# A change to a kernel

A Trainium2 kernel in raw Bass. Each change is traced through the code before it is run; then its result is given, and at the end why.

## The inputs

From the reference program:

~~~python
kernel_name = 'mk_flamingo_gated_d2_seqx_r4_65e72b'
~~~

The reference program's inputs, by name, type and shape:

~~~text
x: float32 [16, 256, 256]
ctx_1024: float32 [16, 256, 256]
g_xattn: float32 [2]
g_ffn: float32 [2]
L0_ffn_w_gate: float32 [704, 256]
L0_ffn_w_up: float32 [704, 256]
L0_ffn_w_down: float32 [256, 704]
L1_ffn_w_fc: float32 [1024, 256]
L1_ffn_b_fc: float32 [1024]
L1_ffn_w_proj: float32 [256, 1024]
L1_ffn_b_proj: float32 [256]
~~~

## The kernel

This version passes the check below. Parts that the changes do not touch are left out, as marked.

~~~python
from contextlib import ExitStack
import numpy as np
import concourse.bass as bass
from concourse import mybir
F32 = mybir.dt.float32
F32R = mybir.dt.float32r
BF16 = mybir.dt.bfloat16
I32 = mybir.dt.int32
U16 = mybir.dt.uint16
ALU = mybir.AluOpType
ACT = mybir.ActivationFunctionType
X = mybir.AxisListType.X
P = 128
B, T, D = 16, 256, 256
C = T // P
KD = D // P
# ... lines 17 to 23 left out
NH = 16
HD = D // NH
PAIRS = NH // 2
# ... lines 27 to 37 left out
        self.j, self.par = j, par
        self.i = j * 2 + par
    def shifted(self, n):
        q, par = divmod(self.par + n, 2)
        other = Batch(self.j + q if q else self.j, par)
        if isinstance(other.i, int) and not 0 <= other.i < B:
            return None
        return other
    def count(self, each, k):
        return self.j * (2 * each) + (self.par * each + k)
def upto(steps, b, name):
    return b.count(len(steps), steps.index(name) + 1)
def over_batches(eng, body, ahead=2, behind=2):
    head, tail = (behind + 1) // 2, (ahead + 1) // 2
    for j in range(head):
        body(Batch(j, 0))
        body(Batch(j, 1))
    with eng.Fori(head, B // 2 - tail) as j:
        body(Batch(j, 0))
        body(Batch(j, 1))
    for j in range(B // 2 - tail, B // 2):
        body(Batch(j, 0))
        body(Batch(j, 1))
def build(nc, x, ctx_1024, g_xattn, g_ffn, w_gate_up, w_down, w_fc, b_fc, w_proj, b_proj,
          ident, decay, rope_cos, rope_sin, alibi, out):
    x_v = x.rearrange("(b c p) d -> b p c d", c=C, p=P)
    ctx_v = ctx_1024.rearrange("(b c p) d -> b p c d", c=C, p=P)
    out_v = out.rearrange("(b c p) d -> b p c d", c=C, p=P)
    with ExitStack() as keep:
        def sb(name, shape, dt, scope=keep, side="left"):
            return scope.enter_context(nc.sbuf_tensor(name, shape, dt, side=side))
        xres = sb("xres", [P, B * C, D], F32)
        ctx = sb("ctx", [P, B * C, D], F32)
        gates = sb("gates", [P, 4], F32)
        idf = sb("idf", [P, P], F32)
        idb = sb("idb", [P, P], BF16)
        w_fc_t = sb("w_fc_t", [P, KD, I1], BF16)
        w_proj_t = sb("w_proj_t", [P, KH1, D], BF16)
        bias3 = sb("bias3", [P, I1 + D], BF16)
        ones3 = sb("ones3", [P, P], BF16)
        neg_half = sb("neg_half", [P, C], F32)
        loaded = [keep.enter_context(nc.semaphore(name)) for name in ("even_rows_loaded", "odd_rows_loaded")]
        def tiles(t, b):
            return t[:, bass.ds(b.i * C, C), :]
        def load(sp, b):
            sp.dma_start(tiles(xres, b), x_v[b.i]).then_inc(loaded[b.par], 16)
            sp.dma_start(tiles(ctx, b), ctx_v[b.i]).then_inc(loaded[b.par], 16)
        w2t = sb("w2t", [P, KH0, D], F32, side="right")
        weights = ExitStack()
        w1h = sb("w1h", [P, KD, 2 * I0], F32R, weights)
        w1l = sb("w1l", [P, KD, 2 * I0], F32R, weights)
        dec = sb("dec", [P, 2, P], F32, weights)
        build_main(nc, load, loaded, out_v, g_xattn, g_ffn, w_gate_up, w_down, w_fc, b_fc, w_proj, b_proj, ident, decay,
                   rope_cos, rope_sin, alibi, xres, ctx, gates, idf, idb, neg_half,
                   w1h, w1l, w2t, dec, w_fc_t, w_proj_t, bias3, ones3, tiles, weights.close)
V_LN = ["stats0", "stats1", "aggr0", "aggr1"]
V_LN1 = V_LN + ["var"]
V_SCALE = ["amax", "scale", "rinv"]
V_ROUND = ["up", "codes"]
V_QK = ["stats0", "stats1", "aggr0", "aggr1", "var", "rope_k", "k_hi", "rstd4", "norm0", "norm1", "rope_q", "q_hi"]
V_QK_FIRST = ["stats0", "stats1", "aggr0", "aggr1", "var", "rope_k", "rstd4", "norm0", "norm1", "k_hi", "rope_q", "q_hi"]
G_QK = ["k_cos", "k_sin", "rstd", "k_lo", "q_cos", "q_sin", "q_lo"]
G_QK_FIRST = ["k_cos", "k_sin", "rstd", "q_cos", "q_sin", "k_lo", "q_lo"]
V_OUT = ["recip0", "recip1", "share0", "share1", "add"]
V_IN1 = ["amax", "pow2", "magic"]
V_HID1 = ["amax", "pow2", "magic"]
V_W = ["amax", "scale", "rinv", "times", "up", "codes", "dequant"]
W_PARTS = (("w1a", 8 * D), ("w1b", 2 * I0 // P * D - 8 * D), ("w2", C * I0))
WA, WB, W2 = range(3)
NQ = (I1 + D) // P
L0_AHEAD = 4
L0_BEHIND = 4
FFN_AHEAD = 6
FFN_BEHIND = 2
TG = 8
# ... lines 113 to 119 stand in the diff
    with ExitStack() as keep:
        left, right = ExitStack(), ExitStack()
        def low(name, shape, dt):
            return left.enter_context(nc.sbuf_tensor(name, shape, dt))
        def high(name, shape, dt):
            return right.enter_context(nc.sbuf_tensor(name, shape, dt, side="right"))
        def psum(name, shape, dt=F32):
            return banks.enter_context(nc.psum_tensor(name, shape, dt))
        def sem(name):
            return keep.enter_context(nc.semaphore(name))
        NBY, NBH = C * D // QB0, C * I0 // QB0
        a_cos = high("cos", [P, C * D], F32)
        a_sin = high("sin", [P, C * D], F32)
        a_bias = high("bias", [P, C * NH], F32)
        a_bias_hi = high("bias_hi", [P, C * NH], F32R)
        a_bias_lo = high("bias_lo", [P, C * NH], F32)
        a_stats = high("a_stats", [P, 2, C, 6], F32)
        a_mv = high("a_mv", [P, 2, C, 2], F32)
        a_var = high("a_var", [P, 2, C], F32)
        a_rstd = high("a_rstd", [P, 2, C], F32)
        a_rstd4 = high("a_rstd4", [P, 2, C], F32)
        a_v_aug = high("v_aug", [P, 2, C, NH, 2 * HD], F32)
        bfp = high("w34_magic", [P, 2, C * I1 // QB1], F32)
        braw = high("braw", [NQ, P], F32)
        brest = high("brest", [NQ, P], F32)
        bparts = high("bparts", [NQ, 3, P], BF16)
        graw = high("graw", [P, 4], F32)
        lasting, right = right, ExitStack()
        w_raw, w_mag, w_codes, w_amax, w_rinv = {}, {}, {}, {}, {}
        for part in (W2, WA, WB):
            name, width = W_PARTS[part]
            w_raw[part] = high(name + "_raw", [P, width], F32)
            w_mag[part] = high(name + "_mag", [P, width], BF16)
            w_codes[part] = high(name + "_codes", [P, width], BF16)
            w_amax[part] = high(name + "_amax", [P, width // QB0], F32)
            w_rinv[part] = high(name + "_rinv", [P, width // QB0], F32)
        right.close()
        a_qn = high("qn", [P, C, D], F32)
        a_part_cos = high("part_cos", [P, 2, C * D], F32)
        a_part_sin = high("part_sin", [P, 2, C * D], F32)
        a_roped = high("roped", [P, 2, C * D], F32)
        rope_set, right = right, ExitStack()
        stats = low("stats", [P, 2, 2, C, 6], F32)
        mv = low("mv", [P, 2, 2, C, 2], F32)
        eps = low("eps", [P, 2, C], F32)
        minus_one = low("minus_one", [P, 2, C], F32)
        pow_half = low("pow_half", [P, 2, C], F32)
        var = low("var", [P, 2, C], F32)
        rstd = low("rstd", [P, 2, 2, C], F32)
        neg_rstd = low("neg_rstd", [P, 2, C], F32)
        shift = low("shift", [P, 2, 2, C], F32)
        sq = low("sq", [P, 2, C, D], F32)
        xn = low("xn", [P, 2, C, D], F32)
        mix = low("mix", [P, 2, C, D], F32)
        yn = low("yn", [P, 2, C, D], F32)
        ys = low("ys", [P, C * D], F32)
        yup = low("yup", [P, C * D], F32)
        ymag = low("ymag", [P, C * D], BF16)
        ycode = low("ycode", [P, C * D], BF16)
        yq = low("yq", [P, C, D], F32)
        yscale = low("yscale", [P, 2, NBY], F32)
        yrinv = low("yrinv", [P, 2, NBY], F32)
        yth = low("yth", [P, KD, C, P], F32R)
        ytl = low("ytl", [P, KD, C, P], F32R)
        sg = high("sg", [P, 4, HALF], F32)
        h = high("h", [P, C * I0], F32)
        hs = high("hs", [P, C * I0], F32)
        hup = high("hup", [P, C * I0], F32)
        hmag = high("hmag", [P, C * I0], BF16)
        hcode = high("hcode", [P, C * I0], BF16)
        hscale = high("hscale", [P, 2, NBH], F32)
        hrinv = high("hrinv", [P, 2, NBH], F32)
        hq = high("hq", [P, C * I0], F32)
        hqt = high("hqt", [P, 2 * C, KH0 // 2, P], F32)
        right.close()
        left.close()
        free_layer0_weights()
        a_stack = low("stack", [P, 2, 2, C, NH, SLOT], F32)
        a_stack_t = [low("stack_t0", [P, 2, PAIRS, T], F32R), high("stack_t1", [P, 2, PAIRS, T], F32R)]
        a_maxima = low("maxima", [P, 2, C, NH], F32)
        a_neg_max_t = low("neg_max_t", [NH, 2, T], F32R)
        a_probs = high("probs", [P, 8, 2, T], F32)
        a_pv_t = high("pv_t", [P, 4, T], F32)
        a_denom = high("denom", [P, C, NH], F32)
        a_attn = high("attn", [P, C, D], F32)
        right.close()
        w3_raw = low("w3_raw", [P, I1 // P * D], F32)
        rope_set.close()
        left.close()
        F_NB, F_NBH = C * D // QB1, C * I1 // QB1
        w4_raw = low("w4_raw", [P, C * I1], F32)
        w3_codes = low("w3_codes", [P, I1 // P * D], BF16)
        w4_codes = low("w4_codes", [P, C * I1], BF16)
        left.close()
        f_hup = low("f_hup", [P, C * I1], F32)
        f_ht = low("f_ht", [P, 2, C, KH1, P], BF16)
        f_h = low("f_h", [P, 2, C * I1], F32)
        f_hcode = low("f_hcode", [P, 2, C, I1], BF16)
        f_stats = high("f_stats", [P, 2, C, 6], F32)
        f_var = high("f_var", [P, 2, C], F32)
        f_rstd = high("f_rstd", [P, 2, C], F32)
        f_shift = high("f_shift", [P, 2, C], F32)
        f_xn = high("f_xn", [P, 2, C * D], F32)
        f_xup = high("f_xup", [P, C * D], F32)
        f_xmag = high("f_xmag", [P, 2, F_NB], F32)
        f_xcode = high("f_xcode", [P, 2, C, D], BF16)
        f_xt = high("f_xt", [P, 2, KD, C, P], BF16)
        f_y = high("f_y", [P, 2, C, D], F32)
        f_hmag = high("f_hmag", [P, 2, F_NBH], F32)
        keep.enter_context(lasting)
        keep.enter_context(left)
        keep.enter_context(right)
        banks = ExitStack()
        ps_gu = psum("ps_gu", [P, 4, 512])
        ps_r = psum("ps_r", [P, C, D])
        ps_ta = psum("ps_ta", [P, 512])
        ps_tb = psum("ps_tb", [P, 512])
        ps_o = psum("ps_o", [P, C, D])
        banks.close()
        a_ps_t = psum("a_ps_t", [P, 2, 512])
        a_ps_m = psum("a_ps_m", [P, 2, 2, T])
        a_ps_s = psum("a_ps_s", [P, 2, 2, T])
        a_ps_pv = psum("a_ps_pv", [P, 2, 512])
        banks.close()
        f_small = psum("f_ps_small", [P, 512])
        f_ps_h0 = psum("f_ps_h0", [P, 512])
        f_ps_fc = [psum(f"f_ps_fc{c}", [P, 2, 512]) for c in range(C)]
        f_ps_h = [f_ps_h0, psum("f_ps_h1", [P, 512])]
# ... lines 248 to 259 stand in the diff
        f_hmax = f_small[:, 128:128 + F_NBH]
        v_xln, v_mix, v_yln, v_out = sem("v_xln"), sem("v_mix"), sem("v_yln"), sem("x2_ready")
        g_const, g_ln_step, g_ln = sem("g_ln_constants"), sem("g_ln_step"), sem("g_ln")
        v_yscale, v_yround, v_low = sem("v_yscale"), sem("v_yround"), sem("v_yt_low")
        v_mul, v_hscale, v_hround = sem("v_mul"), sem("v_hscale"), sem("v_hround")
        g_xsum, g_ys, g_yq, g_hs, g_hq = (sem(f"g_{n}") for n in ("xsum", "ys", "yq", "hs", "hq"))
        a_sq, a_xn, a_yn, a_yt = sem("a_sq"), sem("a_xnorm"), sem("a_ynorm"), sem("a_yt_high")
        a_ymag, a_hmag = sem("a_ymag"), sem("a_hmag")
        a_ht_first = sem("a_first_hidden_part")
        a_silu, a_ht = sem("a_silu"), sem("a_ht")
        t_r, t_yt, t_gu, t_ht, t_o = sem("t_r"), sem("t_yt"), sem("t_gu"), sem("t_ht"), sem("t_o")
        alone = sem("waits_alone")
        gates_loaded, const_loaded, bias_loaded = sem("gates_loaded"), sem("const_loaded"), sem("bias_loaded")
        gates_ready, idb_ready, g_laid = sem("gates_ready"), sem("idb_ready"), sem("g_constants_laid")
        bias_part, bias_rest, bias_placed = sem("bias_part"), sem("bias_rest"), sem("bias_placed")
        w_loaded = [sem(f"{name}_loaded") for name, _ in W_PARTS]
        v_w = [sem(f"{name}_steps") for name, _ in W_PARTS]
        a_wmag = [sem(f"{name}_magnitude") for name, _ in W_PARTS]
        t_w1, a_w1, v_w1low, t_w2, a_w2 = (sem(n) for n in ("t_w1", "w1_high_ready", "w1_low_ready", "t_w2", "w2_ready"))
        w34_loaded = [sem(f"w{n}_loaded") for n in (3, 4)]
        v_w34, g_w34_up, g_w34, t_w34, a_w34 = (sem(n) for n in ("v_w34", "w34_up", "w34_codes_ready", "t_w34", "w34_ready"))
        w1_turns = [(kc, n0) for kc in range(KD) for n0 in (0, 4)] + [(kc, 8) for kc in range(KD)]
        def w1_span(k):
            kc, n0 = w1_turns[k]
            return kc, slice(n0 * P, min(n0 + 4, 2 * I0 // P) * P)
        def blocks(t):
            return t.rearrange("p (q e) -> p q e", e=QB0)
        def spread(t, n):
            return t.unsqueeze(2).to_broadcast([P, n, QB0])
        def flat(t):
            return t.rearrange("p c d -> p (c d)")
        first, second, third, fourth = (Batch(n // 2, n % 2) for n in range(4))
        last = Batch(B // 2 - 1, 1)
        a_tables, a_bias_split = sem("tables_loaded"), sem("bias_split")
        a_laid = [sem("even_stack_laid_out"), sem("odd_stack_laid_out")]
        a_v_aug_laid = sem("v_aug_laid_out")
        a_v_qk, a_g_qk, a_v_max, a_v_out = sem("v_qk"), sem("g_qk"), sem("v_max"), sem("a_v_out")
        a_t_t, a_t_m, a_t_s, a_t_pv, a_t_out, a_t_mt = (sem(f"a_{n}") for n in ("t_t", "t_m", "t_s", "t_pv", "t_out", "t_mt"))
        a_v, a_t, a_exp, a_pv, a_mt = (sem(f"a_{n}") for n in ("a_v", "a_t", "a_exp", "a_pv", "a_mt"))
        a_max_row = [sem("even_max_rows"), sem("odd_max_rows")]
        a_alone = sem("a_waits_alone")
        f_v_ln, f_g_rstd, f_v_shift, f_a_norm = sem("f_v_ln"), sem("f_rstd_ready"), sem("f_shift_ready"), sem("f_normed")
        f_v_in, f_g_up, f_v_code = sem("f_v_in"), sem("f_xup_ready"), sem("f_xcode_ready")
        f_v_hid, f_g_hup, f_v_hcode, f_v_y = sem("f_v_hid"), sem("f_hup_ready"), sem("f_hcode_ready"), sem("f_v_y")
        f_t_x, f_t_fc, f_t_h, f_t_o = sem("f_t_x"), sem("f_t_fc"), sem("f_t_h"), sem("f_t_o")
        f_a_x, f_a_gelu, f_a_h = sem("f_a_x"), sem("f_a_gelu"), sem("f_a_h")
        f_stored = [sem("even_rows_stored"), sem("odd_rows_stored")]
        f_stores_begun = sem("stores_begun")
        f_alone = sem("f_waits_alone")
        def f_blocks(t):
            return t.rearrange("p (q e) -> p q e", e=QB1)
        def f_spread(t, n):
            return t.unsqueeze(2).to_broadcast([P, n, QB1])
        last = Batch(B // 2 - 1, 1)
        lead = [Batch(n // 2, n % 2) for n in range(FFN_AHEAD)]
        def v_qk_steps(b):
            return V_QK if b.shifted(-1) else V_QK_FIRST
        def g_qk_steps(b):
            return G_QK if b.shifted(-1) else G_QK_FIRST
        def upto_w(name):
            return V_W.index(name) + 1
        block = keep.enter_context(nc.Block())
        @block.sync
        def _(sp):
            w1_v = w_gate_up.rearrange("(n p) d -> p n d", p=P)
            sp.dma_start(w_raw[WA][:, :].rearrange("p (n d) -> p n d", d=D), w1_v[:, 0:8, :]).then_inc(w_loaded[WA], 16)
            load(sp, first)
            sp.dma_start(w_raw[WB][:, :].rearrange("p (n d) -> p n d", d=D), w1_v[:, 8:, :]).then_inc(w_loaded[WB], 16)
            load(sp, second)
            sp.dma_start(w_raw[W2][:, :].rearrange("p (n d) -> p n d", d=I0),
                         w_down.rearrange("(n p) d -> p n d", p=P)).then_inc(w_loaded[W2], 16)
            sp.dma_start(a_cos[:, :], rope_cos).then_inc(a_tables, 16)
            sp.dma_start(a_sin[:, :], rope_sin).then_inc(a_tables, 16)
            sp.dma_start(a_bias[:, :], alibi).then_inc(a_tables, 16)
# ... lines 334 to 337 left out
            def at_place_max(b):
                sp.wait_ge(a_mt, b.count(1, 1))
                for half in range(2):
                    row = half * SLOT + R_MAX
                    sp.dma_start(a_stack_t[b.par][row:row + 1, 0, :, :].bitcast(F32),
                                 a_neg_max_t[half:NH:2, b.par, :].bitcast(F32)).then_inc(a_max_row[b.par], 16)
# ... lines 344 to 366 left out
        def _(pe):
            def turn_w1(k):
                kc, n0 = w1_turns[k]
# ... lines 370 to 373 left out
                for m, n in enumerate(range(n0, min(n0 + 4, 2 * I0 // P))):
                    at = (n - (0 if n0 < 8 else 8)) * D + kc * P
                    ins = nc.tensor.transpose(ps_gu[:, k % 4, m * P:(m + 1) * P], w_raw[part][:, at:at + P], idf[:, :])
                ins.then_inc(t_w1, 1)
            def turn_w2(k):
# ... lines 379 to 383 left out
                for m in range(4):
                    kk, c = 2 * k + m // 2, m % 2
                    rows = P if kk < KH0 - 1 else LAST0
                    at = c * I0 + kk * P
                    ins = nc.tensor.transpose(bank[0:rows, m * P:(m + 1) * P], w_raw[W2][:, at:at + rows], idf[:, :])
                ins.then_inc(t_w2, 1)
            def turn_w34(k):
# ... lines 391 to 394 left out
                bank = a_ps_m[:, at].rearrange("p a t -> p (a t)").bitcast(BF16)
                for m in range(8):
                    if n == 0:
                        ins = nc.tensor.transpose(bank[:, m * P:(m + 1) * P],
                                                  w3_codes[:, m * D + at * P:m * D + (at + 1) * P], idb[:, :])
                    else:
                        col = (m % 2) * I1 + (4 * at + m // 2) * P
                        ins = nc.tensor.transpose(bank[:, m * P:(m + 1) * P], w4_codes[:, col:col + P], idb[:, :])
                ins.then_inc(t_w34, 1)
# ... lines 404 to 413 left out
            def l0_turn_input(b):
# ... lines 415 to 418 left out
                for kc in range(KD):
                    for c in range(C):
                        ins = nc.tensor.transpose(bank[:, (kc * C + c) * P:(kc * C + c + 1) * P],
                                                  yq[:, c, kc * P:(kc + 1) * P], idf[:, :])
                ins.then_inc(t_yt, 1)
            def l0_gate_up(b):
                pe.wait_ge(a_yt, b.count(1, 1))
                pe.wait_ge(v_low, b.count(1, 1))
                if not b.shifted(-1):
                    pe.wait_ge(v_w1low, len(w1_turns))
                for u in range(4):
                    c, half, slot = u // 2, u % 2, u % 2
                    if u >= 2:
                        pe.wait_ge(v_mul, b.count(4, u - 1))
                    elif b.shifted(-1):
                        pe.wait_ge(v_mul, b.shifted(-1).count(4, u + 3))
                    for which in range(2):
                        at = which * I0 + half * HALF
                        cols = slice(at, at + HALF)
                        into = ps_gu[:, 2 * slot + which, 0:HALF]
                        for kc in range(KD):
                            nc.tensor.matmul(into, yth[:, kc, c, :], w1h[:, kc, cols], start=kc == 0, stop=False)
                            nc.tensor.matmul(into, yth[:, kc, c, :], w1l[:, kc, cols], start=False, stop=False)
                            ins = nc.tensor.matmul(into, ytl[:, kc, c, :], w1h[:, kc, cols], start=False, stop=kc == KD - 1)
                    ins.then_inc(t_gu, 1)
            def l0_turn_hidden(b, g):
                c, first_k = g // 2, (g % 2) * (KH0 // 2)
                if g == 0:
                    pe.wait_ge(g_hq, b.count(1, 1))
                    if not b.shifted(-1):
                        pe.wait_ge(a_w2, KH0 // 2)
                if g >= 2:
                    pe.wait_ge(a_ht, b.count(4, g - 1))
                elif b.shifted(-1):
                    pe.wait_ge(a_ht, b.shifted(-1).count(4, g + 3))
                bank = (ps_ta, ps_tb)[g % 2]
                for n in range(KH0 // 2):
                    k = first_k + n
                    rows = P if k < KH0 - 1 else LAST0
                    ins = nc.tensor.transpose(bank[0:rows, n * P:(n + 1) * P],
                                              hq[:, c * I0 + k * P:c * I0 + k * P + rows], idf[:, :])
                ins.then_inc(t_ht, 1)
            def l0_down(b, g):
                c, first_k = g // 2, (g % 2) * (KH0 // 2)
                if g:
                    pe.wait_ge(a_ht, b.count(4, g + 1))
                else:
                    pe.wait_ge(a_ht_first, b.count(1, 1))
                if g == 0 and b.shifted(-1):
                    pe.wait_ge(v_out, b.shifted(-1).count(1, 1))
                for n in range(KH0 // 2):
                    if g == 0 and n == 1:
                        pe.wait_ge(a_ht, b.count(4, 1))
                    k = first_k + n
                    rows = P if k < KH0 - 1 else LAST0
                    ins = nc.tensor.matmul(ps_o[:, c, :], hqt[0:rows, g, n, :], w2t[0:rows, k, :],
                                           start=k == 0, stop=k == KH0 - 1)
                ins.then_inc(t_o, 1)
            def l0_hidden_out(b, nxt):
                l0_turn_hidden(b, 0)
                l0_turn_hidden(b, 1)
                l0_down(b, 0)
                l0_turn_hidden(b, 2)
                l0_down(b, 1)
                if nxt:
                    l0_turn_input(nxt)
                l0_turn_hidden(b, 3)
                l0_down(b, 2)
                l0_down(b, 3)
            def l0_body(b):
                l0_gate_up(b)
                if b.shifted(-1):
                    l0_hidden_out(b.shifted(-1), b.shifted(1))
                else:
                    l0_turn_input(b.shifted(1))
                    for k in range(KH0 // 2):
                        turn_w2(k)
                if b.shifted(3):
                    l0_decayed_sum(b.shifted(3))
            def at_turn(b, g):
                if g == 0:
# ... lines 500 to 507 stand in the diff
                    for c in range(C):
                        ins = nc.tensor.transpose(
                            a_ps_t[:, g % 2, (n * C + c) * P:(n * C + c + 1) * P],
                            a_stack[:, b.par, which, c, 2 * pair:2 * pair + 2, :].rearrange("p h s -> p (h s)"), idf[:, :])
                ins.then_inc(a_t_t, 1)
            def at_scores_for_max(b, m):
# ... lines 514 to 527 stand in the diff
                                           a_stack_t[b.par][rows, 1, pair, :], start=True, stop=True)
                ins.then_inc(a_t_m, 1)
            def at_turn_max(b):
                pe.wait_ge(a_v_max, b.count(MU, MU))
                for c in range(C):
                    ins = nc.tensor.transpose(a_ps_m[0:NH, 0, 0, c * P:(c + 1) * P], a_maxima[:, b.par, c, :], idf[:, :])
                ins.then_inc(a_t_mt, 1)
            def at_scores(b, u):
                quad, kc, half = u // 4, u // 2 % 2, u % 2
# ... lines 537 to 549 stand in the diff
                quad, kc = g // 2, g % 2
                pe.wait_ge(a_exp, b.count(SU, 2 * g + 2))
                if g == 0:
                    pe.wait_ge(a_v, b.count(1, 1))
                if kc == 0:
                    if quad >= 2:
                        pe.wait_ge(a_pv, b.count(4, quad - 1))
                    elif b.shifted(-1):
                        pe.wait_ge(a_v_out, upto(V_OUT, b.shifted(-1), f"share{quad}"))
                for n in range(4):
                    ins = nc.tensor.matmul(a_ps_pv[32 * n:32 * n + 32, quad % 2, 0:T], a_v_aug[:, b.par, kc, 4 * quad + n, :],
                                           a_probs[:, (2 * g + n % 2) % 8, n // 2, :], start=kc == 0, stop=kc == 1)
                ins.then_inc(a_t_pv, 1)
            def at_turn_out(b):
                pe.wait_ge(a_pv, b.count(4, 4))
                for c in range(C):
                    for quad in range(4):
                        ins = nc.tensor.transpose(a_ps_pv[:, c, quad * P:(quad + 1) * P], a_pv_t[:, quad, c * P:(c + 1) * P],
                                                  idf[:, :])
                    ins.then_inc(a_t_out, 1)
            def at_body(b):
                nxt = b.shifted(1)
                if not nxt:
                    at_turn_max(b)
                    pe.wait_ge(a_mt, B)
                    turn_w34(0)
                    turn_w34(1)
                for g in range(6):
                    if g == 2 and b.shifted(-1):
                        at_turn_out(b.shifted(-1))
                    if nxt:
                        at_turn(nxt, g)
                        if g == 1:
                            at_turn_max(b)
                u = 0
                for g in range(6, TG):
                    at_scores(b, u)
                    if nxt:
                        at_turn(nxt, g)
                    u += 1
                for m in range(MU):
                    if nxt:
                        at_scores_for_max(nxt, m)
                    if m % 8 != 7:
                        at_scores(b, u)
                        u += 1
                        if u % 2 == 0 and u >= 4:
                            at_times_v(b, (u - 4) // 2)
                    if not nxt and m == 8:
                        turn_w34(2)
                        turn_w34(3)
                    if not nxt and m == 12:
                        ff_turn_input(lead[0])
                if not nxt:
                    pe.wait_ge(a_w34, 4)
                    pe.wait_ge(bias_placed, 48)
                    ff_fc(lead[0], 0)
                    ff_fc(lead[0], 1)
                at_times_v(b, PG - 1)
            def ff_turn_input(b):
                pe.wait_ge(f_v_code, b.count(1, 1))
                if b.shifted(-1):
                    pe.wait_ge(f_a_x, b.shifted(-1).count(1, 1))
                if b.shifted(-3):
                    pe.wait_ge(f_a_h, b.shifted(-3).count(C, 1))
                bank = f_ps_x.bitcast(BF16)
                for kc in range(KD):
                    for c in range(C):
                        ins = nc.tensor.transpose(bank[:, (kc * C + c) * P:(kc * C + c + 1) * P],
                                                  f_xcode[:, b.par, c, kc * P:(kc + 1) * P], idb[:, :])
                ins.then_inc(f_t_x, 1)
            def ff_fc(b, u):
                c, half = u // 2, u % 2
                cols = slice(half * 512, (half + 1) * 512)
# ... lines 624 to 627 left out
                elif u >= 2:
                    pe.wait_ge(a_exp, SU * B)
                nc.tensor.matmul(f_ps_fc[u // 2][:, u % 2, :], ones3[:, :], bias3[:, cols], start=True, stop=False)
                for kc in range(KD):
                    ins = nc.tensor.matmul(f_ps_fc[u // 2][:, u % 2, :], f_xt[:, b.par, kc, c, :], w_fc_t[:, kc, cols],
                                           start=False, stop=kc == KD - 1)
                ins.then_inc(f_t_fc, 1)
            def ff_turn_hidden(b, c):
# ... lines 636 to 642 left out
                for k in range(KH1):
                    ins = nc.tensor.transpose(f_ps_h[c][:, :].bitcast(BF16)[:, k * P:(k + 1) * P],
                                              f_hcode[:, b.par, c, k * P:(k + 1) * P], idb[:, :])
                ins.then_inc(f_t_h, 1)
            def ff_proj(b, c):
# ... lines 648 to 653 left out
                for k in range(KH1):
                    ins = nc.tensor.matmul(f_ps_o[:, c, :], f_ht[:, b.par, c, k, :], w_proj_t[:, k, :],
                                           start=False, stop=k == KH1 - 1)
                ins.then_inc(f_t_o, 1)
# ... lines 658 to 683 left out
            for g in range(TG):
# ... lines 685 to 699 left out
            for m in range(6, MU):
# ... lines 701 to 714 left out
        def _(act):
# ... lines 716 to 718 left out
            def w1_high(k):
                kc, cols = w1_span(k)
                act.wait_ge(t_w1, k + 1)
                nc.scalar.copy(w1h[:, kc, cols], ps_gu[:, k % 4, 0:cols.stop - cols.start]).then_inc(a_w1, 1)
            def w2_out(k):
                act.wait_ge(t_w2, k + 1)
                bank = (ps_ta, ps_tb)[k % 2]
                for m in range(2):
                    rows = P if 2 * k + m < KH0 - 1 else LAST0
                    ins = nc.scalar.copy(w2t[0:rows, 2 * k + m, :], bank[0:rows, m * D:(m + 1) * D])
                ins.then_inc(a_w2, 1)
            def w34_out(k):
# ... lines 731 to 733 left out
                nc.scalar.copy(to, a_ps_m[:, at].rearrange("p a t -> p (a t)").bitcast(BF16)).then_inc(a_w34, 1)
# ... lines 735 to 763 left out
            def l0_silu(b, u):
                act.wait_ge(t_gu, b.count(4, u + 1))
                if b.shifted(-1):
                    act.wait_ge(v_mul, b.shifted(-1).count(4, u + 1))
                nc.scalar.activation(sg[:, u, :], ps_gu[:, 2 * (u % 2), 0:HALF], ACT.Silu, scale=-1.0).then_inc(a_silu, 1)
            def l0_hidden_out(b, g):
                act.wait_ge(t_ht, b.count(4, g + 1))
                if b.shifted(-1):
                    act.wait_ge(t_o, b.shifted(-1).count(4, g + 1))
                bank = (ps_ta, ps_tb)[g % 2]
                if g == 0:
                    nc.scalar.copy(hqt[:, 0, 0], bank[:, 0:P]).then_inc(a_ht_first, 1)
                    nc.scalar.copy(hqt[:, 0, 1:3].rearrange("p a b -> p (a b)"), bank[:, P:3 * P]).then_inc(a_ht, 1)
                elif g % 2 == 0:
                    nc.scalar.copy(hqt[:, g].rearrange("p a b -> p (a b)"), bank[:, 0:3 * P]).then_inc(a_ht, 1)
                else:
                    nc.scalar.copy(hqt[0:LAST0, g, 2, :], bank[0:LAST0, 2 * P:3 * P])
                    nc.scalar.copy(hqt[:, g, 0:2].rearrange("p a b -> p (a b)"), bank[:, 0:2 * P]).then_inc(a_ht, 1)
            def l0_y_magic(b):
                act.wait_ge(g_ys, b.count(1, 1))
                if b.shifted(-1):
                    act.wait_ge(v_yround, upto(V_ROUND, b.shifted(-1), "codes"))
                nc.scalar.activation(ymag[:, :], ys[:, :], ACT.Abs, scale=FP4_LIFT).then_inc(a_ymag, 1)
            def l0_hidden_magic(b):
                act.wait_ge(g_hs, b.count(1, 1))
                if b.shifted(-1):
                    act.wait_ge(v_hround, upto(V_ROUND, b.shifted(-1), "codes"))
                nc.scalar.activation(hmag[:, :], hs[:, :], ACT.Abs, scale=FP4_LIFT).then_inc(a_hmag, 1)
            def l0_body(b):
                prv = b.shifted(-1)
                if b.shifted(1):
                    l0_y_magic(b.shifted(1))
                l0_silu(b, 0)
                if b.shifted(3):
                    l0_x_norm(b.shifted(3))
                l0_silu(b, 1)
                l0_silu(b, 2)
                l0_silu(b, 3)
                if prv:
                    l0_hidden_out(prv, 0)
                    l0_hidden_out(prv, 1)
                else:
                    w_magnitude(W2)
                if b.shifted(4):
                    l0_square(b.shifted(4))
                if prv:
                    l0_hidden_out(prv, 2)
                if b.shifted(1):
                    l0_input_out(b.shifted(1))
                if prv:
                    l0_hidden_out(prv, 3)
                else:
                    for k in range(KH0 // 2):
                        w2_out(k)
                if b.shifted(2):
                    l0_y_norm(b.shifted(2))
                l0_hidden_magic(b)
            def at_v_of(b):
                if b.shifted(-2):
                    act.wait_ge(a_t_pv, b.shifted(-2).count(PG, PG))
                elif b.i == 0:
                    act.wait_ge(a_v_aug_laid, 1)
                nc.scalar.copy(a_v_aug[:, b.par, :, :, 0:HD].rearrange("p c h d -> p (c h) d"),
                               tiles(ctx, b).rearrange("p c (h d) -> p (c h) d", d=HD)).then_inc(a_v, 1)
            def at_turned(b, g):
                act.wait_ge(a_t_t, b.count(TG, g + 1))
                if g == 0 and b.shifted(-2):
                    act.wait_ge(a_t_s, b.shifted(-2).count(SU, SU))
                pair = 2 * (g // 2)
                nc.scalar.copy(a_stack_t[b.par][:, g % 2, pair:pair + 2, :].rearrange("p a t -> p (a t)"),
                               a_ps_t[:, g % 2, :]).then_inc(a_t, 1)
            def at_exponent(b, u):
                act.wait_ge(a_t_s, b.count(SU, u + 1))
                if u >= 8:
# ... lines 838 to 844 stand in the diff
                    act.wait_ge(a_t_out, b.shifted(-1).count(2, 2))
                nc.scalar.copy(a_pv_t[:, quad, :], a_ps_pv[:, quad % 2, 0:T]).then_inc(a_pv, 1)
            def at_max_out(b):
                act.wait_ge(a_t_mt, b.count(1, 1))
                if b.shifted(-2):
                    act.wait_ge(a_max_row[b.par], b.j * 32)
                nc.scalar.mul(a_neg_max_t[:, b.par, :], a_ps_m[0:NH, 0, 0, :], -1.0).then_inc(a_mt, 1)
            def at_body(b):
                nxt = b.shifted(1)
                if nxt:
                    at_turned(nxt, 0)
                    at_max_out(b)
                    for g in range(1, 6):
                        at_turned(nxt, g)
                else:
                    at_max_out(b)
                    w34_out(0)
                    w34_out(1)
                for u in range(2):
                    at_exponent(b, u)
                    if nxt:
                        at_turned(nxt, 6 + u)
                for u in range(2, SU):
                    at_exponent(b, u)
                    if u % 4 == 2 and u >= 6:
                        at_pv_out(b, (u - 6) // 4)
                    if u == 8 and nxt:
                        at_v_of(nxt)
                    if not nxt and u == 9:
                        w34_out(2)
                        w34_out(3)
                    if not nxt and u in (3, 7, 11):
                        ff_norm(lead[u // 4])
                    if not nxt and u == 14:
                        ff_input_out(lead[0])
                at_pv_out(b, 3)
            def ff_norm(b):
                act.wait_ge(f_v_shift, b.count(1, 1))
                if b.shifted(-2):
                    act.wait_ge(f_g_up, b.shifted(-2).count(1, 1))
                for c in range(C):
                    nc.scalar.activation(f_xn[:, b.par, c * D:(c + 1) * D], tiles(xres, b)[:, c, :], ACT.Identity,
                                         bias=f_shift[:, b.par, c:c + 1], scale=f_rstd[:, b.par, c:c + 1]).then_inc(f_a_norm, 1)
            def ff_input_out(b):
                act.wait_ge(f_t_x, b.count(1, 1))
                if b.shifted(-2):
                    act.wait_ge(f_t_fc, b.shifted(-2).count(4, 4))
                nc.scalar.copy(f_xt[:, b.par].rearrange("p a c t -> p (a c t)"), f_ps_x.bitcast(BF16)).then_inc(f_a_x, 1)
            def ff_gelu(b, u):
                act.wait_ge(f_t_fc, b.count(4, u + 1))
                if u == 0 and b.shifted(-2):
                    act.wait_ge(f_g_hup, b.shifted(-2).count(1, 1))
                nc.scalar.activation(f_h[:, b.par, u * 512:(u + 1) * 512], f_ps_fc[u // 2][:, u % 2, :], ACT.Gelu).then_inc(f_a_gelu, 1)
            def ff_hidden_out(b, c):
                act.wait_ge(f_t_h, b.count(C, c + 1))
                if b.shifted(-2):
                    act.wait_ge(f_t_o, b.shifted(-2).count(C, c + 1))
                nc.scalar.copy(f_ht[:, b.par, c].rearrange("p k t -> p (k t)"), f_ps_h[c][:, :].bitcast(BF16)).then_inc(f_a_h, 1)
            def ff_body(b):
                fwd = b.shifted(2)
                if fwd:
                    ff_gelu(fwd, 0)
                    ff_gelu(fwd, 1)
                if b.shifted(5):
                    ff_norm(b.shifted(5))
                if fwd:
                    ff_gelu(fwd, 2)
                ff_hidden_out(b, 0)
                if b.shifted(3):
                    ff_input_out(b.shifted(3))
                if fwd:
                    ff_gelu(fwd, 3)
                ff_hidden_out(b, 1)
            act.dma_start(idf[:, :], ident).then_inc(const_loaded, 16)
# ... lines 919 to 946 left out
            for g in range(TG):
# ... lines 948 to 961 left out
        def _(pool):
# ... lines 963 to 1056 left out
            def at_body(b):
# ... lines 1058 to 1064 left out
                elif b.shifted(1):
# ... lines 1066 to 1133 left out
        def _(dve):
# ... lines 1135 to 1184 left out
            def l0_multiply(b, u):
                c, half = u // 2, u % 2
# ... lines 1187 to 1189 left out
                at = c * I0 + half * HALF
# ... lines 1191 to 1288 left out
            def w1_low(k):
                kc, cols = w1_span(k)
                dve.wait_ge(a_w1, k + 1)
                nc.vector.tensor_tensor(w1l[:, kc, cols], ps_gu[:, k % 4, 0:cols.stop - cols.start],
                                        w1h[:, kc, cols].bitcast(F32), ALU.subtract).then_inc(v_w1low, 1)
# ... lines 1294 to 1335 left out
            def at_high_part(b, which):
                step = (R_HI2, HD)[which]
                dve.wait_ge(a_v_qk, upto(v_qk_steps(b), b, ("rope_q", "rope_k")[which]))
                if b.shifted(-2):
                    dve.wait_ge(a_t_t, b.shifted(-2).count(TG, TG))
# ... lines 1341 to 1347 left out
            def at_row_max(b, m):
                quad, c, half = m // 4, m // 2 % 2, m % 2
                dve.wait_ge(a_t_m, b.count(MU, m + 1))
                if m == 0 and b.shifted(-2):
                    dve.wait_ge(a_t_mt, b.shifted(-2).count(1, 1))
                nc.vector.tensor_reduce(a_maxima[:, b.par, c, 4 * quad + half:4 * quad + half + 3:2], max_bank(m), X,
                                        ALU.max).then_inc(a_v_max, 1)
# ... lines 1355 to 1368 left out
            def at_body(b):
# ... lines 1370 to 1379 left out
                for m in range(MU):
# ... lines 1381 to 1438 left out
            def ff_hidden_codes(b, c):
# ... lines 1440 to 1443 left out
                half = slice(c * I1, (c + 1) * I1)
                mags = slice(c * F_NBH // C, (c + 1) * F_NBH // C)
                nc.vector.tensor_tensor(f_blocks(f_hcode[:, b.par, c]), f_blocks(f_hup[:, half]),
# ... lines 1447 to 1511 left out
            for m in range(MU):
# ... lines 1513 to 1520 left out
            dve.wait_ge(a_t, TG * B)
# ... lines 1522 to 1545 left out
def constants():
# ... lines 1547 to 1553 left out
    freqs = np.outer(np.arange(T, dtype=f32), inv_freq)
# ... lines 1555 to 1558 left out
    alibi = (np.arange(T, dtype=f32)[:, None] * slopes[None, :]).reshape(C, P, NH).transpose(1, 0, 2).reshape(P, C * NH)
# ... lines 1560 to 1563 left out
def kernel(x, ctx_1024, g_xattn, g_ffn, L0_ffn_w_gate, L0_ffn_w_up, L0_ffn_w_down,
# ... lines 1565 to 1567 left out
    arrays = {
        "x": np.asarray(x).reshape(B * T, D), "ctx_1024": np.asarray(ctx_1024).reshape(B * T, D),
# ... lines 1570 to 1577 left out
    out = nc.dram_tensor("out_x", (B * T, D), F32, kind="ExternalOutput").ap()
    build(nc, *args, out)
    r = run_bass_kernel_spmd(nc, [arrays], core_ids=[0])
    return r.results[0]["out_x"].reshape(B, T, D)
~~~

## The check

Each version is built for the chip and then run in the instruction-level simulator with its race detector on. The run must end, and the outputs must be finite and agree with the reference within bounds. A version can fail by a data race, a semaphore race, a deadlock, NaN or inf, wrong values, a read of memory that it has not written, or a refusal by the build. The simulator fills memory that was never written with NaN and refuses most reads of bytes that still belong to an earlier tile.

## Change 1, to the kernel above

~~~diff
--- before.py
+++ after.py
@@ -113,7 +113,6 @@
 MU = 16
 SU = 16
 PG = 8
-LAST_IN_TURN_BANKS = 6
 def build_main(nc, load, loaded, out_v, g_xattn, g_ffn, w_gate_up, w_down, w_fc, b_fc, w_proj, b_proj, ident, decay,
                rope_cos, rope_sin, alibi, xres, ctx, gates, idf, idb, neg_half,
                w1h, w1l, w2t, dec, w_fc_t, w_proj_t, bias3, ones3, tiles, free_layer0_weights):
@@ -248,12 +247,20 @@
         f_ps_o = psum("f_ps_o", [P, C, D])
         keep.enter_context(banks)
         def max_bank(m):
-            pair, half = m // 2, m % 2
-            if pair >= 2 and pair % 2 == 0:
-                return a_ps_t[:, half, :].rearrange("p (a t) -> p a t", t=T)
-            return a_ps_m[:, half]
-        def group_in_same_max_bank(m):
-            return m - 4 if m >= 6 else m - 2
+            if m % 3 == 1:
+                return a_ps_t[:, 0, :].rearrange("p (a t) -> p a t", t=T)
+            return a_ps_m[:, 0 if m % 3 == 2 else 1]
+        def score_bank(b, u):
+            if u < 4 or not b.shifted(1):
+                return a_ps_s[:, u % 2]
+            if u % 3 == 1:
+                return a_ps_t[:, 1, :].rearrange("p (a t) -> p a t", t=T)
+            return a_ps_s[:, 0 if u % 3 == 2 else 1]
+        def last_in_score_bank(b, u):
+            if not b.shifted(1):
+                return u - 2
+            return {2: 0, 3: 1, 5: 2, 6: 3}.get(u, u - 3)
+        M_LAST_IN_T, U_LAST_IN_T = MU - 3, SU - 3
         f_ps_x = f_ps_h0[:, 0:KD * C * P // 2]
         f_mv = f_small[:, 0:4 * C].rearrange("p (a c s) -> p a c s", a=2, c=C)
         f_xmax = f_small[:, 64:64 + F_NB]
@@ -500,8 +507,10 @@
                     pe.wait_ge(a_g_qk, upto(g_qk_steps(b), b, "q_lo"))
                 if g >= 2:
                     pe.wait_ge(a_t, b.count(TG, g - 1))
-                elif b.shifted(-1):
-                    pe.wait_ge(a_v_max, b.shifted(-1).count(MU, 2 * LAST_IN_TURN_BANKS + g + 1))
+                elif b.shifted(-1) and g == 0:
+                    pe.wait_ge(a_v_max, b.shifted(-1).count(MU, M_LAST_IN_T + 1))
+                elif b.shifted(-2):
+                    pe.wait_ge(a_exp, b.shifted(-2).count(SU, U_LAST_IN_T + 1))
                 which = g % 2
                 for n in range(2):
                     pair = 2 * (g // 2) + n
@@ -514,14 +523,14 @@
                 quad, c, half = m // 4, m // 2 % 2, m % 2
                 rows = slice(half * SLOT, (half + 1) * SLOT)
                 pe.wait_ge(a_t, b.count(TG, 2 * quad + 2))
-                if m == 0 and b.shifted(-1):
+                if m >= 3:
+                    pe.wait_ge(a_v_max, b.count(MU, m - 2))
+                elif m == 1:
+                    pe.wait_ge(a_t, b.count(TG, TG - 1))
+                elif m == 2 and b.shifted(-1):
                     pe.wait_ge(a_mt, b.shifted(-1).count(1, 1))
-                if m in (4, 5):
-                    pe.wait_ge(a_t, b.count(TG, TG + m - 5))
-                elif m >= 2:
-                    pe.wait_ge(a_v_max, b.count(MU, group_in_same_max_bank(m) + 1))
                 elif b.shifted(-1):
-                    pe.wait_ge(a_v_max, b.shifted(-1).count(MU, MU + m - 1))
+                    pe.wait_ge(a_v_max, b.shifted(-1).count(MU, MU))
                 for n in range(2):
                     pair = 2 * quad + n
                     ins = nc.tensor.matmul(max_bank(m)[:, n, :], a_stack_t[b.par][rows, 0, pair, c * P:(c + 1) * P],
@@ -537,13 +546,15 @@
                 rows = slice(half * SLOT, (half + 1) * SLOT)
                 if u == 0:
                     pe.wait_ge(a_max_row[b.par], b.j * 32 + 32)
-                if u >= 2:
-                    pe.wait_ge(a_exp, b.count(SU, u - 1))
-                elif b.shifted(-1):
+                if u == 4 and b.shifted(1):
+                    pe.wait_ge(a_t, b.shifted(1).count(TG, TG))
+                elif u >= 2:
+                    pe.wait_ge(a_exp, b.count(SU, last_in_score_bank(b, u) + 1))
+                elif u < 2 and b.shifted(-1):
                     pe.wait_ge(a_exp, b.shifted(-1).count(SU, SU + u - 1))
                 for n in range(2):
                     pair = 2 * quad + n
-                    ins = nc.tensor.matmul(a_ps_s[:, half, n, :], a_stack_t[b.par][rows, 1, pair, kc * P:(kc + 1) * P],
+                    ins = nc.tensor.matmul(score_bank(b, u)[:, n, :], a_stack_t[b.par][rows, 1, pair, kc * P:(kc + 1) * P],
                                            a_stack_t[b.par][rows, 0, pair, :], start=True, stop=True)
                 ins.then_inc(a_t_s, 1)
             def at_times_v(b, g):
@@ -838,7 +849,7 @@
                     act.wait_ge(a_t_pv, b.count(PG, (u - 8) // 2 + 1))
                 elif b.shifted(-1):
                     act.wait_ge(a_t_pv, b.shifted(-1).count(PG, (u + 8) // 2 + 1))
-                nc.scalar.activation(a_probs[:, u % 8], a_ps_s[:, u % 2], ACT.Exp).then_inc(a_exp, 1)
+                nc.scalar.activation(a_probs[:, u % 8], score_bank(b, u), ACT.Exp).then_inc(a_exp, 1)
             def at_pv_out(b, quad):
                 act.wait_ge(a_t_pv, b.count(PG, 2 * quad + 2))
                 if b.shifted(-1):
~~~

### Trace

1. Hunks in order.
   - `LAST_IN_TURN_BANKS` is removed.
   - `max_bank(m)` rotates over three banks: `a_ps_m[:, 1]` (M1), `a_ps_t[:, 0]` (T0), `a_ps_m[:, 0]` (M0). New `score_bank`, `last_in_score_bank`, `M_LAST_IN_T`, `U_LAST_IN_T`; scores use S0, S1 and `a_ps_t[:, 1]` (T1).
   - `at_turn`: the g = 0 and g = 1 waits (`a_v_max`, `a_exp`).
   - `at_scores_for_max`: waits on `a_v_max`, `a_t`, `a_mt`.
   - `at_scores`: waits on `a_t`, `a_exp`; new output bank.
   - `at_exponent` reads `score_bank(b, u)`.

2. Bank tables. Max groups: m = 0 M1, 1 T0, 2 M0, 3 M1, 4 T0, ..., 13 T0, 14 M0, 15 M1. `M_LAST_IN_T` = 13, which is right. Scores with a next batch: u = 0..3 S0 S1 S0 S1, 4 T1, 5 S0, 6 S1, 7 T1, ..., 13 T1, 14 S0, 15 S1. `U_LAST_IN_T` = 13, also right. The last batch alternates S0 and S1.

3. Are the views legal? T0 and T1 are 512 fp32, one 2 KiB bank each, seen as [P, 2, 256]. Each matmul writes 256 columns with `start=True, stop=True`, so no accumulation is open across calls. The Exp output `a_probs[:, u % 8]` is [P, 2, T], matching the input. DVE reduces a PSUM view and ACT reads one; both engines may read PSUM.

4. Max reuse in a steady batch. For m >= 3, `a_v_max` must reach count m-2, so group m-3, the previous user of that bank, has been read. m = 3 waits for group 0 (M1), m = 8 for group 5 (M0), m = 15 for group 12 (M1). m = 0 on M1 waits for the previous batch's count 16, hence its m = 15. m = 2 on M0 waits for `a_mt` of the previous batch; that batch's `at_turn_max` wrote M0 after `a_v_max` 16, and `a_mt` marks ACT's read of it. The moved `a_mt` wait therefore covers exactly the bank that needs it.

5. m = 1 on T0 waits for `a_t` 7, the copy of turn g = 6, the last turn in T0. In `at_body`, turns 6 and 7 precede the `for m in range(MU)` loop on PE, so this wait can be met there. ACT's order is exponent 0, turned 6, exponent 1, turned 7; scores 0 and 1 are issued on PE before or beside those turns. No cycle appears.

6. Score reuse. u = 2 waits count 1 (u = 0), u = 3 count 2, u = 5 count 3 (u = 2, S0), u = 6 count 4 (u = 3, S1), u = 7 count 5 (u = 4, T1), u = 15 count 13 (u = 12, S1). u = 4 waits for all eight turn copies of the next batch, so turn g = 7 has left T1. ACT makes that copy right after exponent 1, before exponent 2, and PE has issued turn 7 before m = 0. u = 0 and 1 wait for the previous batch's counts 15 and 16, the last S0 and S1 readers. In the last batch `u - 2` matches alternation.

7. Turn entries. g = 0 (T0) waits for group 13 of the previous batch. g = 1 (T1): in `at_body(b)` the turned batch is b+1, and T1 last held scores of b-1, which is `shifted(-2)`, count 14. At b = 0 that is None and T1 had no scores; at b = 1 it is batch 0. Inside `Fori` the counts stay linear in j.

8. Do later tenants of these banks collide? `f_ps_h0` takes T1, and `ff_turn_input(lead[0])` writes it at m = 12 of the last batch. PE has already passed `at_scores(last, 0)`, which waits for the previous batch's `a_exp` 15, past its u = 13. `f_small` takes T0, whose last max readers are on DVE. `f_ps_fc` in M waits for `a_w34` 4; in S, for `a_exp` SU·B. These close.

9. The prologue for the first batch has no `at_body` before it. Printed there on PE are `for g in range(TG):` and then `for m in range(6, MU):`, with both bodies left out. Groups 0 to 5 of the first batch are therefore issued ahead of the second loop, somewhere in lines 685 to 699. Were they issued inside the turn loop?

10. The old waits allowed that: m = 0..3 were in M and needed only `a_t` 2 (`2 * quad + 2`) and `a_v_max`, while m = 4 and 5 needed `a_t` 7 and 8. Six groups are just what g = 2..7 gives when one group follows each turn, m = g - 2: m = 4 after turn 6, m = 5 after turn 7. Two after each odd turn from g = 3 also gives six. A split at 6 has little other purpose if all groups follow the turns.

11. With the new code under such interleaving, m = 1 executes `pe.wait_ge(a_t, b.count(TG, TG - 1))`, a count of 7 for the first batch. It would sit on PE after turn 3 at the latest. `a_t` rises by one per `at_turned`, each needing `a_t_t` from a PE turn, so only 4 turns could be copied. PE would wait for 7 while turns 4, 5 and 6 stand behind it on the same queue. Nothing else printed increments `a_t`. That would be a hang in the first attention batch, on every schedule.

12. If instead groups 0 to 5 all follow turn 7, `a_t` reaches 8 and m = 1 proceeds; the version is then clean by steps 3 to 8. The exact placement is not printed. The diff leaves the prologue untouched although the first group needing a finished turn moved from m = 4 to m = 1.

13. Weighing: steady state, loop ends and later bank tenants all close, so no race or wrong value is found. The single exposed place is the first batch's prologue, where the surviving split at 6 suggests groups interleaved with turns. A deadlock there would be met first and be certain. The forecast leans to a hang, with real uncertainty because the bodies of those loops are left out.

Verdict before the run: it deadlocks (chance of passing: 45 in 100).

### Result

The version passed the check. It also gave the right result on a Trainium2 chip.

## Why change 1 passed

A near version failed with a data race:

~~~text
PsumBankConflict: PSUM bank conflict (core 0): PE WRITE(f_ps_h0) and the earlier Activation READ(a_ps_t) both use PSUM bank 1, partitions 0-31, and nothing orders them: the earlier instruction is Activation instruction #815 and engine PE is only synchronized with Activation instructions through #811.
Prior Instruction I-4809 : ACT Activation wait:S[a_t_pv]>=123 out=[dt.float32@probs_set+2560:[[4096, 128], [1, 512]]] in=[dt.float32@a_ps_t_set+512:[[1024, 128], [1, 512]], 0, 1, 0] func=ActivationFunctionType.Exp  update:S[a_a_exp]++1
[cut]
~~~

From that version to this one:

~~~diff
--- before.py
+++ after.py
@@ -251,11 +251,13 @@
                 return a_ps_t[:, 0, :].rearrange("p (a t) -> p a t", t=T)
             return a_ps_m[:, 0 if m % 3 == 2 else 1]
-        def score_bank(u):
-            if u < 4:
+        def score_bank(b, u):
+            if u < 4 or not b.shifted(1):
                 return a_ps_s[:, u % 2]
             if u % 3 == 1:
                 return a_ps_t[:, 1, :].rearrange("p (a t) -> p a t", t=T)
             return a_ps_s[:, 0 if u % 3 == 2 else 1]
-        def last_in_score_bank(u):
+        def last_in_score_bank(b, u):
+            if not b.shifted(1):
+                return u - 2
             return {2: 0, 3: 1, 5: 2, 6: 3}.get(u, u - 3)
         M_LAST_IN_T, U_LAST_IN_T = MU - 3, SU - 3
@@ -547,11 +549,11 @@
                 if u == 4 and b.shifted(1):
                     pe.wait_ge(a_t, b.shifted(1).count(TG, TG))
-                elif u >= 2 and u != 4:
-                    pe.wait_ge(a_exp, b.count(SU, last_in_score_bank(u) + 1))
+                elif u >= 2:
+                    pe.wait_ge(a_exp, b.count(SU, last_in_score_bank(b, u) + 1))
                 elif u < 2 and b.shifted(-1):
                     pe.wait_ge(a_exp, b.shifted(-1).count(SU, SU + u - 1))
                 for n in range(2):
                     pair = 2 * quad + n
-                    ins = nc.tensor.matmul(score_bank(u)[:, n, :], a_stack_t[b.par][rows, 1, pair, kc * P:(kc + 1) * P],
+                    ins = nc.tensor.matmul(score_bank(b, u)[:, n, :], a_stack_t[b.par][rows, 1, pair, kc * P:(kc + 1) * P],
                                            a_stack_t[b.par][rows, 0, pair, :], start=True, stop=True)
                 ins.then_inc(a_t_s, 1)
@@ -848,5 +850,5 @@
                 elif b.shifted(-1):
                     act.wait_ge(a_t_pv, b.shifted(-1).count(PG, (u + 8) // 2 + 1))
-                nc.scalar.activation(a_probs[:, u % 8], score_bank(u), ACT.Exp).then_inc(a_exp, 1)
+                nc.scalar.activation(a_probs[:, u % 8], score_bank(b, u), ACT.Exp).then_inc(a_exp, 1)
             def at_pv_out(b, quad):
                 act.wait_ge(a_t_pv, b.count(PG, 2 * quad + 2))
~~~

The tightest place is T1, `a_ps_t[:, 1]`, at the end of attention. `f_ps_h0` takes the same bank (bank 1 in the message), and `ff_turn_input(lead[0])` transposes into it at `m == 12` of the last batch.

`if u < 4 or not b.shifted(1):` keeps the last batch's scores in `a_ps_s`. T1's last Exp reader is then u = 13 of the batch before, and PE has passed `b.shifted(-1).count(SU, SU + u - 1)` at u = 0, a count covering that batch's u = 14.

The near version's `score_bank(u)` sent u = 13 of the last batch to T1. Its message fits exactly: `probs_set+2560` is slot 5 of 512, `a_t_pv` 123 is 15·8 + 3, so u = 13 of batch 15. At m = 12 PE issues that score, then `at_times_v(b, 5)`, which waits only for `a_exp` 12 of that batch (u = 11), then the transpose. ACT issues u = 11, the two activations of `ff_norm(lead[2])`, u = 12 and u = 13, which matches #811 to #815.

The message supplies the rule, two engines unordered on one bank, and the Trainium skill's PSUM page states the collision as a hardware error. Only this version is reported run on a chip; no chip run of the near version is reported.

The trace in hindsight. Step 10 went wrong, and step 13 built the verdict on it; step 9 only asked the question, and step 11 holds only under the order that step 10 favoured. From `for m in range(6, MU):` step 10 inferred that groups 0 to 5 of the first batch are issued between turns, so that `pe.wait_ge(a_t, b.count(TG, TG - 1))` would stand ahead of turn 6. No printed line places them there, and step 12 itself states that the version is clean if they follow turn 7. The pass shows that m = 1 is not stuck ahead of the turn it needs; the actual order remains unprinted. Step 12's last sentence is also wrong as worded: m = 0 already waits for two finished turns in both versions (`2 * quad + 2`), and what moved from m = 4 to m = 1 is the wait for turn 6.

What the printed code did support was in `at_body`: turns 6 and 7 come before the group loop, so the new wait can be met there. Steps 2 to 8 recount correctly, and step 8 already closed the real risk through the u = 0 wait, resting on step 2's alternation. It left `f_small`'s writers unquoted. Step 13 then let an inference from a loop bound outweigh these closures, and never named the T1 handover as the riskiest access. The hang, the only fault it raised, does not exist in this version.

To carry over. When scores borrow a PSUM bank that a later phase takes over, check the last batch's final reader of that bank against the `a_exp` count PE has actually waited for before the new tenant's first write. A loop bound alone does not establish the issue order of a prologue.
